# A change to a kernel

A Trainium2 kernel in Tile for eight cores. Each change is traced through the code before it is run; then its result is given, and at the end why.

## The inputs

From the reference program:

~~~python
kernel_name = 'mk_pixart_seq_d1_seqx_r4_5fe24f'
~~~

The reference program's inputs, by name, type and shape, before any split over the cores:

~~~text
x: bfloat16 [16, 256, 256]
cond_1024: bfloat16 [16, 256]
ctx_1024: bfloat16 [16, 256, 256]
L0_xcond_W_mod: bfloat16 [256, 1536]
L0_xcond_b_mod: bfloat16 [1536]
L0_xcond_W_qkv: bfloat16 [256, 768]
L0_xcond_b_qkv: bfloat16 [768]
L0_xcond_W_proj: bfloat16 [256, 256]
L0_xcond_b_proj: bfloat16 [256]
L0_xcond_W_qc: bfloat16 [256, 256]
L0_xcond_b_qc: bfloat16 [256]
L0_xcond_W_kvc: bfloat16 [256, 512]
L0_xcond_b_kvc: bfloat16 [512]
L0_xcond_W_cproj: bfloat16 [256, 256]
L0_xcond_b_cproj: bfloat16 [256]
L0_xcond_W_mlp1: bfloat16 [256, 1024]
L0_xcond_b_mlp1: bfloat16 [1024]
L0_xcond_W_mlp2: bfloat16 [1024, 256]
L0_xcond_b_mlp2: bfloat16 [256]
~~~

## The kernel

This version passes the check below.

~~~python
from concourse import mybir
from concourse.libnrt import PhysicalAddress
from concourse.masks import make_identity
from concourse.replica_groups import get_dma_mask_from_physical, logical_to_physical_core_id
ACT = mybir.ActivationFunctionType
ALU = mybir.AluOpType
AX = mybir.AxisListType
BF = mybir.dt.bfloat16
F32 = mybir.dt.float32
EPS = 1e-6
SAFE = 65536.0
W8 = ("core_a", "core_b", "hbm")
def input_shard_spec():
    return {
        "x": (W8, None, None),
        "cond_1024": (W8, None),
        "ctx_1024": (W8, None, None),
    }
def kernel(tc, ins, outs):
    nc = tc.nc
    out = outs[0]
    g = lambda n: ins["L0_xcond_" + n]
    with (
        tc.sbuf_pool(name="w", bufs=1) as wp,
        tc.psum_pool(name="ps", bufs=2) as pS,
        tc.psum_pool(name="pv", bufs=1) as pV,
        tc.psum_pool(name="pm", bufs=3) as pM,
    ):
        sb = lambda shape, dt, name: wp.tile(shape, dt, name=name)
        bank = lambda name: pM.tile([128, 2, 256], F32, name=name, tag="M")
        bankb = lambda name: pM.tile([128, 2, 512], BF, name=name, tag="M")
        big = lambda name: pS.tile([128, 2, 2, 256], F32, name=name, tag="S")
        xt = [sb([128, 2, 256], BF, f"x{b}") for b in range(2)]
        ct = [sb([128, 2, 256], BF, f"c{b}") for b in range(2)]
        rowsC = sb([4, 128], BF, "rowsC")
        rowsA = sb([18, 128], BF, "rowsA")
        rowsB = sb([14, 128], BF, "rowsB")
        brow = sb([128, 3, 256], BF, "brow")
        bgate = sb([128, 2, 256], BF, "bgate")
        nc.gpsimd.memset(bgate[:], 0.0)
        nc.gpsimd.memset(brow[:], 0.0)
        wmod = sb([128, 2, 1536], BF, "wmod")
        wqkv = sb([128, 2, 768], BF, "wqkv")
        wproj = sb([128, 2, 256], BF, "wproj")
        wqc = sb([128, 2, 256], BF, "wqc")
        wkvc = sb([128, 2, 512], BF, "wkvc")
        wcproj = sb([128, 2, 256], BF, "wcproj")
        wm1 = sb([128, 2, 1024], BF, "wm1")
        wm2 = sb([128, 8, 256], BF, "wm2")
        kc = lambda w: w.rearrange("(k p) n -> p k n", p=128)
        tok = lambda t, b: t[b].rearrange("(p j) d -> p j d", j=2)
        vec = lambda v: v.rearrange("(c p) -> c p", p=128)
        row = lambda v, lo: v[lo:lo + 256].unsqueeze(0)
        with tc.block(schedule_with_timeline_sim=True):
            nc.sync.dma_start(out=xt[0][:], in_=tok(ins["x"], 0))
            nc.scalar.dma_start(out=rowsC[:], in_=ins["cond_1024"].rearrange("b (k p) -> (b k) p", p=128))
            nc.scalar.preload_act_table_set("natural_log_exp_and_others")
            dma = nc.sync.dma_start
            dma(out=wmod[:, :, 0:512], in_=kc(g("W_mod"))[:, :, 0:512])
            dma(out=rowsA[0:12, :], in_=vec(g("b_mod")))
            dma(out=wqkv[:], in_=kc(g("W_qkv")))
            dma(out=rowsA[12:18, :], in_=vec(g("b_qkv")))
            dma(out=xt[1][:], in_=tok(ins["x"], 1))
            dma(out=wmod[:, :, 512:768], in_=kc(g("W_mod"))[:, :, 512:768])
            for i in range(2):
                dma(out=bgate[0:1, i, :], in_=row(g("b_mod"), 512 + 768 * i))
            dma(out=brow[0:1, 0, :], in_=row(g("b_proj"), 0))
            dma(out=wproj[:], in_=kc(g("W_proj")))
            dma(out=ct[0][:], in_=tok(ins["ctx_1024"], 0))
            dma(out=wkvc[:], in_=kc(g("W_kvc")))
            dma(out=rowsB[0:2, :], in_=vec(g("b_qc")))
            dma(out=rowsB[2:6, :], in_=vec(g("b_kvc")))
            dma(out=rowsB[6:14, :], in_=vec(g("b_mlp1")))
            dma(out=wqc[:], in_=kc(g("W_qc")))
            dma(out=ct[1][:], in_=tok(ins["ctx_1024"], 1))
            dma(out=wcproj[:], in_=kc(g("W_cproj")))
            dma(out=brow[0:1, 1, :], in_=row(g("b_cproj"), 0))
            dma(out=wmod[:, :, 768:1536], in_=kc(g("W_mod"))[:, :, 768:1536])
            dma(out=wm2[:], in_=kc(g("W_mlp2")))
            dma(out=brow[0:1, 2, :], in_=row(g("b_mlp2"), 0))
            dma(out=wm1[:], in_=kc(g("W_mlp1")))
            ident = sb([128, 128], BF, "ident")
            make_identity(nc, ident[:])
            ones = sb([128, 128], BF, "ones")
            nc.vector.memset(ones[:], 1.0)
            mhalf = sb([128, 2], F32, "mhalf")
            nc.gpsimd.memset(mhalf[:], -0.5)
            epsb = sb([128, 1], F32, "epsb")
            nc.vector.memset(epsb[:], EPS)
            vaug = {}
            for a in "sc":
                for b in range(2):
                    vaug[a, b] = sb([128, 2, 16, 17], BF, f"vaug{a}{b}")
                    nc.gpsimd.memset(vaug[a, b][:, :, :, 16:17], 1.0)
            blk8b = sb([128, 8], BF, "blk8b")
            blk8 = sb([128, 8], F32, "blk8")
            with nc.allow_low_precision("sums of 0/1 entries"):
                nc.vector.tensor_reduce(blk8b[:], ident[:].rearrange("p (h s) -> p h s", s=16), axis=AX.X, op=ALU.add)
            nc.vector.tensor_copy(blk8[:], blk8b[:])
            prod = sb([128, 4], F32, "prod")
            def stats(src, name, on_pool):
                st = sb([128, 2, 6], F32, name + "st")
                mv = sb([128, 2, 2], F32, name + "mv")
                rs = sb([128, 2], F32, name + "rs")
                for j in range(2):
                    nc.vector.bn_stats(st[:, j, :], src[:, j, :])
                for j in range(2):
                    nc.vector.bn_aggr(mv[:, j, :], st[:, j, :])
                if on_pool:
                    ve = sb([128, 2], F32, name + "ve")
                    nc.vector.tensor_scalar(ve[:], mv[:, :, 1], EPS, None, ALU.add)
                    nc.gpsimd.tensor_tensor(rs[:], ve[:], mhalf[:], ALU.pow)
                else:
                    lv = sb([128, 2], F32, name + "lv")
                    nc.scalar.activation(lv[:], mv[:, :, 1], ACT.Ln, bias=epsb[:])
                    nc.scalar.activation(rs[:], lv[:], ACT.Exp, scale=-0.5)
                return mv, rs
            def norm_T(src, name, xT, on_pool, eng, mod_b=None, on_act_T=False):
                mv, rs = stats(src, name, on_pool)
                xn = sb([128, 2, 256], BF, name + "xn")
                for j in range(2):
                    eng.tensor_scalar(xn[:, j, :], src[:, j, :], mv[:, j, 0:1], rs[:, j:j + 1], ALU.subtract, ALU.mult)
                yield
                tp = bankb(name + "tp")
                tpv = tp[:, 0, :].rearrange("p (c t) -> p c t", c=2)
                for c in range(2):
                    for j in range(2):
                        nc.tensor.transpose(tpv[:, c, j * 128:(j + 1) * 128], xn[:, j, c * 128:(c + 1) * 128], ident[:])
                if mod_b is None:
                    nc.vector.tensor_copy(xT[:], tpv)
                else:
                    i0, b = mod_b
                    for c in range(2):
                        if on_act_T and c:
                            nc.scalar.activation(xT[:, c, :], tpv[:, c, :], ACT.Identity, scale=mod[:, i0 + 2 + c, b:b + 1], bias=mod[:, i0 + c, b:b + 1])
                        else:
                            nc.vector.tensor_scalar(xT[:, c, :], tpv[:, c, :], mod[:, i0 + 2 + c, b:b + 1], mod[:, i0 + c, b:b + 1], ALU.mult, ALU.add)
                yield
            def chan_mm(ps, w, lo, xT):
                for k in range(2):
                    nc.tensor.matmul(ps, lhsT=w[:, k, lo:lo + 128], rhs=xT[:, k, :], start=k == 0, stop=k == 1)
            def tok_mm(ps, w, lo, xT, j, bias, nk=2):
                for k in range(nk):
                    nc.tensor.matmul(ps, lhsT=xT[:, k, j * 128:(j + 1) * 128], rhs=w[:, k, lo:lo + 256], start=k == 0, stop=bias is None and k == nk - 1)
                if bias is not None:
                    nc.tensor.matmul(ps, lhsT=ones[:], rhs=bias, start=False, stop=True)
            def copy(dst, src, on_act):
                if on_act:
                    nc.scalar.copy(dst, src)
                else:
                    nc.vector.tensor_copy(dst, src)
            def make_q(w, lo, xT, bcol, q, n, on_act):
                ps = bank(f"{n}qp")
                for m in range(2):
                    chan_mm(ps[:, m, :], w, lo + m * 128, xT)
                for m in range(2):
                    if on_act and m == 0:
                        nc.scalar.activation(q[:, m, :], ps[:, m, :], ACT.Identity, bias=bcol(m))
                    else:
                        nc.vector.tensor_scalar(q[:, m, :], ps[:, m, :], bcol(m), None, ALU.add)
                yield
            def make_k(w, lo, xT, k, n, on_act):
                ps = bank(f"{n}kp")
                for m in range(2):
                    chan_mm(ps[:, m, :], w, lo + m * 128, xT)
                copy(k[:], ps[:], on_act)
                yield
            def make_v(w, lo, xT, va, n, on_act):
                ps = bank(f"{n}vp")
                for j in range(2):
                    tok_mm(ps[:, j, :], w, lo, xT, j, None)
                copy(va[:, :, :, 0:16], ps[:].rearrange("p j (h d) -> p j h d", d=16), on_act)
                yield
            def sq_max(t, mx, n, eng, on_act=False):
                sq = sb([128, 2, 256], BF, n + "sq")
                if on_act:
                    nc.scalar.activation(sq[:], t[:], ACT.Square)
                else:
                    eng.tensor_tensor(sq[:], t[:], t[:], ALU.mult)
                yield
                ps = bank(n + "np")
                for i in range(4):
                    c, tt = i // 2, i % 2
                    nc.tensor.matmul(ps[:, 0, i * 8:i * 8 + 8], lhsT=sq[:, c, tt * 128:(tt + 1) * 128], rhs=blk8b[:], start=True, stop=True)
                nc.vector.tensor_reduce(mx, ps[:, 0, 0:32], axis=AX.X, op=ALU.max)
                yield
            def guard(n, ai, mx, k, ks, on_act):
                ps = bank(n + "pr")
                for i in range(2):
                    nc.tensor.matmul(ps[:, 0, i * 128:(i + 1) * 128], lhsT=mx[:, i:i + 1].to_broadcast([128, 128]), rhs=ident[:], start=True, stop=True)
                m2 = sb([128, 2], F32, n + "m2")
                rec = sb([128, 1], F32, n + "rec")
                nc.vector.tensor_reduce(m2[:], ps[:, 0, :].rearrange("p (i k) -> p i k", i=2), axis=AX.X, op=ALU.max)
                nc.vector.tensor_scalar(prod[:, ai:ai + 1], m2[:, 0:1], m2[:, 1:2], SAFE, ALU.mult, ALU.max)
                nc.vector.reciprocal(rec[:], prod[:, ai:ai + 1])
                nc.vector.tensor_scalar(rec[:], rec[:], SAFE, None, ALU.mult)
                for c in range(2):
                    if on_act and c:
                        nc.scalar.activation(ks[:, c, :], k[:, c, :], ACT.Copy, scale=rec[:])
                    else:
                        nc.vector.tensor_scalar(ks[:, c, :], k[:, c, :], rec[:], None, ALU.mult)
                yield
            def mask_q(qm, q, order):
                for h in range(8):
                    o = qm[:, :, h, :]
                    if order[h] == "a":
                        nc.scalar.activation(o, q[:], ACT.Copy, scale=blk8[:, h:h + 1])
                    else:
                        eng = nc.vector if order[h] == "v" else nc.gpsimd
                        eng.tensor_scalar(o, q[:], blk8[:, h:h + 1], None, ALU.mult)
                    if h % 4 == 3:
                        yield
            colsA = sb([128, 18], F32, "colsA")
            colsB = sb([128, 14], F32, "colsB")
            sl = sb([128, 2, 2], BF, "sl")
            mod = sb([128, 8, 2], F32, "mod")
            cA = lambda i: colsA[:, i:i + 1]
            cB = lambda i: colsB[:, i:i + 1]
            def mod_cols(i0, src0, name):
                ps = bank(name)
                pv = ps[:, 0, 0:8]
                for i in range(4):
                    for k in range(2):
                        nc.tensor.matmul(pv[:, 2 * i:2 * i + 2], lhsT=wmod[:, k, (src0 + i) * 128:(src0 + i + 1) * 128], rhs=sl[:, :, k], start=k == 0, stop=k == 1)
                nc.vector.tensor_tensor(mod[:, i0:i0 + 4, :], pv.rearrange("p (i b) -> p i b", b=2), colsA[:, src0:4 + src0].unsqueeze(2).to_broadcast([128, 4, 2]), ALU.add)
            def cond_path():
                pc = bankb("cc_ps")
                nc.tensor.transpose(pc[:, 0, 0:4], rowsC[:], ident[0:4, 0:4])
                cc = sb([128, 4], F32, "cc")
                cl = sb([128, 4], F32, "cl")
                ce = sb([128, 4], F32, "ce")
                nc.vector.tensor_scalar(cl[:], pc[:, 0, 0:4], -80.0, None, ALU.max)
                nc.scalar.activation(ce[:], cl[:], ACT.Exp, scale=-1.0)
                nc.vector.tensor_copy(cc[:], pc[:, 0, 0:4])
                nc.vector.tensor_scalar(ce[:], ce[:], 1.0, None, ALU.add)
                nc.vector.reciprocal(ce[:], ce[:])
                nc.vector.tensor_tensor(sl[:].rearrange("p b k -> p (b k)"), ce[:], cc[:], ALU.mult)
                ps = bankb("colsA_ps")
                nc.tensor.transpose(ps[:, 0, 0:18], rowsA[:], ident[0:18, 0:18])
                nc.vector.tensor_copy(colsA[:], ps[:, 0, 0:18])
                for i in (2, 8):
                    nc.vector.tensor_scalar(colsA[:, i:i + 2], colsA[:, i:i + 2], 1.0, None, ALU.add)
                mod_cols(0, 0, "modA")
            def colsB_path():
                pb = bankb("colsB_ps")
                ps = pb[:, 0, :]
                nc.tensor.transpose(ps[:, 0:14], rowsB[:], ident[0:14, 0:14])
                nc.vector.tensor_copy(colsB[:], ps[:, 0:14])
                yield
            sbc = sb([128, 2, 2, 128], BF, "sbc")
            def sbc_path():
                nc.gpsimd.tensor_copy(sbc[:], sl[:].unsqueeze(3).to_broadcast([128, 2, 2, 128]))
                yield
            wpg = [sb([128, 2, 256], BF, f"wpg{b}") for b in range(2)]
            wm2g = [sb([128, 8, 256], BF, f"wm2g{b}") for b in range(2)]
            bpg = [sb([128, 256], BF, f"bpg{b}") for b in range(2)]
            bm2g = [sb([128, 256], BF, f"bm2g{b}") for b in range(2)]
            def gate(b, lo, bi, w, wg, nk, bi2, bg_row, n):
                pb = bank(n)
                ps = pb[:, 0, :]
                for k in range(2):
                    nc.tensor.matmul(ps, lhsT=sbc[:, b, k, :], rhs=wmod[:, k, lo:lo + 256], start=k == 0, stop=False)
                nc.tensor.matmul(ps, lhsT=ones[:], rhs=bgate[:, bi, :], start=False, stop=True)
                gt = sb([128, 256], BF, n + "s")
                nc.vector.tensor_copy(gt[:], ps)
                for k in range(nk):
                    nc.gpsimd.tensor_tensor(wg[:, k, :], w[:, k, :], gt[:], ALU.mult)
                nc.gpsimd.tensor_tensor(bg_row[:], brow[:, bi2, :], gt[:], ALU.mult)
                yield
            def chain(*gens):
                for x in gens:
                    yield from x
            def weave(*gens):
                gens = list(gens)
                while gens:
                    for x in list(gens):
                        if next(x, "end") == "end":
                            gens.remove(x)
                        else:
                            yield
            def drain(x):
                for _ in x:
                    pass
            T = {}
            for b in range(2):
                for nm in ("sx", "tx", "ux", "vx", "sq", "sk", "cq", "ck", "so", "co", "sot", "cot", "sks", "cks"):
                    T[nm, b] = sb([128, 2, 256], BF, f"{nm}{b}")
                for nm in ("sqm", "cqm"):
                    T[nm, b] = sb([128, 2, 8, 256], BF, f"{nm}{b}")
                for nm in ("smx", "cmx"):
                    T[nm, b] = sb([128, 2], BF, f"{nm}{b}")
                for nm in ("x1", "x2"):
                    T[nm, b] = sb([128, 2, 256], F32, f"{nm}{b}")
            def self_prep(b):
                n = f"s{b}"
                a = b == 0
                yield from norm_T(xt[b], n, T["sx", b], not a, nc.vector, (0, b), a)
                yield from make_q(wqkv, 0, T["sx", b], lambda m: cA(12 + m), T["sq", b], n, a)
                yield from make_k(wqkv, 256, T["sx", b], T["sk", b], n, a)
                yield from weave(
                    chain(weave(sq_max(T["sq", b], T["smx", b][:, 0:1], n + "nq", nc.vector), sq_max(T["sk", b], T["smx", b][:, 1:2], n + "nk", nc.vector, a)),
                          guard(n, b, T["smx", b], T["sk", b], T["sks", b], a)),
                    mask_q(T["sqm", b], T["sq", b], "vavpavap" if a else "vvvvvvvp"))
                yield from make_v(wqkv, 512, T["sx", b], vaug["s", b], n, True)
            def ctx_prep(b):
                n = f"t{b}"
                yield from norm_T(ct[b], n, T["tx", b], True, nc.gpsimd)
                yield from make_k(wkvc, 0, T["tx", b], T["ck", b], n, False)
                yield from make_v(wkvc, 256, T["tx", b], vaug["c", b], n, False)
                yield from sq_max(T["ck", b], T["cmx", b][:, 1:2], n + "nk", nc.gpsimd)
            def post_self(b):
                n = f"u{b}"
                while ("s", b, 1) not in done:
                    yield
                ps = bank(f"{n}pp")
                for j in range(2):
                    tok_mm(ps[:, j, :], wpg[b], 0, T["sot", b], j, bpg[b][:])
                nc.vector.tensor_tensor(T["x1", b][:], ps[:], xt[b][:], ALU.add)
                yield
                yield from norm_T(T["x1", b], n, T["ux", b], True, nc.vector)
                yield from make_q(wqc, 0, T["ux", b], lambda m: cB(m), T["cq", b], n, False)
                yield from weave(
                    chain(sq_max(T["cq", b], T["cmx", b][:, 0:1], n + "nq", nc.vector), guard(n, 2 + b, T["cmx", b], T["ck", b], T["cks", b], False)),
                    mask_q(T["cqm", b], T["cq", b], "vvvvvvvp"))
            def post_cross(b):
                n = f"v{b}"
                while ("c", b, 1) not in done:
                    yield
                ps = bank(f"{n}pp")
                for j in range(2):
                    tok_mm(ps[:, j, :], wcproj, 0, T["cot", b], j, brow[:, 1, :])
                nc.vector.tensor_tensor(T["x2", b][:], ps[:], T["x1", b][:], ALU.add)
                yield
                yield from norm_T(T["x2", b], n, T["vx", b], True, nc.vector, (4, b))
            def finish_chunk(a, b, c, pv):
                n = f"f{a}{b}{c}"
                o = T[a + "o", b]
                pvv = pv[:, 0:272].rearrange("p (t h d) -> p t h d", t=2, d=17)
                rec = sb([128, 2, 8], F32, n + "rec")
                nc.vector.reciprocal(rec[:], pvv[:, :, :, 16])
                nc.vector.tensor_tensor(
                    o[:, :, c * 128:(c + 1) * 128].rearrange("p t (h d) -> p t h d", d=16),
                    pvv[:, :, :, 0:16], rec[:].unsqueeze(3).to_broadcast([128, 2, 8, 16]), ALU.mult)
                yield
                tb = bankb(n + "tp")
                tp = tb[:, 0, :]
                for t in range(2):
                    nc.tensor.transpose(tp[:, t * 128:(t + 1) * 128], o[:, t, c * 128:(c + 1) * 128], ident[:])
                bcol = cA(16 + c) if a == "s" else cB(4 + c)
                nc.vector.tensor_scalar(T[a + "ot", b][:, c, :], tp[:, 0:256], bcol, None, ALU.add)
                yield
            order = [("s", 0), ("s", 1), ("c", 0), ("c", 1)]
            tiles = [(a, b, c, hp) for a, b in order for c in range(2) for hp in range(4)]
            g_a = lambda: chain(sbc_path(), colsB_path(), gate(0, 512, 0, wproj, wpg[0], 2, 0, bpg[0], "ga0"), gate(1, 512, 0, wproj, wpg[1], 2, 0, bpg[1], "ga1"))
            g_m = lambda: chain(late_mod(), gate(0, 1280, 1, wm2, wm2g[0], 8, 2, bm2g[0], "gm0"), gate(1, 1280, 1, wm2, wm2g[1], 8, 2, bm2g[1], "gm1"))
            bg_for = {
                ("s", 0): lambda: weave(self_prep(1), chain(g_a(), ctx_prep(0))),
                ("s", 1): lambda: weave(post_self(0), ctx_prep(1)),
                ("c", 0): lambda: weave(post_self(1), g_m()),
                ("c", 1): lambda: post_cross(0),
            }
            def late_mod():
                mod_cols(4, 6, "modM")
                yield
            pvt = {}
            done = set()
            pend = []
            def do_pv(tl, P):
                a, b, c, hp = tl
                if hp == 0:
                    pvt[a, b, c] = pV.tile([128, 512], F32, name=f"pv{a}{b}{c}", tag="V")
                pv = pvt[a, b, c]
                for u in range(2):
                    hl = 2 * hp + u
                    for t in range(2):
                        for kk in range(2):
                            nc.tensor.matmul(pv[:, t * 136 + hl * 17:t * 136 + hl * 17 + 17], lhsT=P[:, kk, u, t * 128:(t + 1) * 128], rhs=vaug[a, b][:, kk, c * 8 + hl, :], start=kk == 0, stop=kk == 1)
                if hp == 3:
                    drain(finish_chunk(a, b, c, pv))
                    done.add((a, b, c))
            cond_path()
            drain(self_prep(0))
            for a, b in order:
                for tl in [t for t in tiles if t[:2] == (a, b)]:
                    _, _, c, hp = tl
                    S = big("S")
                    for kk in range(2):
                        nc.tensor.matmul(S[:, kk, :, :], lhsT=T[a + "ks", b][:, c, kk * 128:(kk + 1) * 128], rhs=T[a + "qm", b][:, c, 2 * hp:2 * hp + 2, :], start=True, stop=True)
                    P = wp.tile([128, 2, 2, 256], BF, name="P", tag="P", bufs=16)
                    nc.scalar.activation(P[:], S[:], ACT.Exp, scale=0.25)
                    pend.append((tl, P))
                bg = bg_for[a, b]()
                while len(pend) > 1:
                    do_pv(*pend.pop(0))
                    for _ in range(3):
                        next(bg, None)
                drain(bg)
            while pend:
                do_pv(*pend.pop(0))
            y = sb([128, 2, 2, 256], BF, "y")
            hT = [sb([128, 8, 256], BF, f"hT{b}") for b in range(2)]
            def mlp1(b):
                for i0 in (0, 4):
                    S = big(f"h{b}{i0}")
                    for i in range(4):
                        chan_mm(S[:, i // 2, i % 2, :], wm1, (i0 + i) * 128, T["vx", b])
                    for i in range(4):
                        nc.scalar.activation(hT[b][:, i0 + i, :], S[:, i // 2, i % 2, :], ACT.Gelu_apprx_tanh, bias=cB(6 + i0 + i))
            def mlp2(b):
                for j in range(2):
                    ps = bank(f"y{b}{j}")
                    tok_mm(ps[:, 0, :], wm2g[b], 0, hT[b], j, bm2g[b][:], nk=8)
                    nc.vector.tensor_tensor(y[:, b, j, :], ps[:, 0, :], T["x2", b][:, j, :], ALU.add)
            drain(post_cross(1))
            mlp1(0)
            mlp1(1)
            mlp2(0)
            mlp2(1)
        every = sb([128, 8, 1024], BF, "every")
        ov = out.rearrange("(r b) (p j) d -> p r b (j d)", r=8, p=128)
        ev = every[:].rearrange("p r (b f) -> p r b f", b=2)
        mine = y[:].rearrange("p b j d -> p (b j d)")
        with tc.collective(replica_groups=[list(range(8))], shared_outs=[every[:]], sems=7) as cc:
            for arm in tc.SwitchCoreId([mybir.EngineType.Pool, mybir.EngineType.SP]):
                r = arm.logical % 8
                phys = lambda i: PhysicalAddress.from_phys(logical_to_physical_core_id(arm.logical - r + i, arm.node_id_4))
                if r == 0:
                    cc.wait_entry_barrier(synchronizes=[])
                    nc.sync.dma_start(out=ov[:, 0], in_=y[:].rearrange("p b j d -> p b (j d)"))
                    for s in range(1, 8):
                        mask = get_dma_mask_from_physical(phys(s).phys, arm.pa.phys)
                        cc.wait_inc(cc.sems[s - 1], bin(mask).count("1"), acquire=[every[:, s]])
                        nc.sync.dma_start(out=ov[:, s], in_=ev[:, s])
                else:
                    dst = phys(0)
                    mask = get_dma_mask_from_physical(arm.pa.phys, dst.phys)
                    cc.remote_dma(every[:, r], mine, remote_sem=cc.sems[r - 1], pid=dst.pnc, routing_id=dst.rid, dma_engine_mask=mask)
~~~

## The check

Each version is built for the chip and then run in the instruction-level simulator with its race detector on. The run must end, and the outputs must be finite and agree with the reference within bounds. A version can fail by a data race, a semaphore race, a deadlock, NaN or inf, wrong values, a read of memory that it has not written, or a refusal by the build. The simulator fills memory that was never written with NaN and refuses most reads of bytes that still belong to an earlier tile. Tile gives a tile its slot at its first write; tiles of one tag take their slots in the order in which the code first writes them, while other ready work may be reordered; a deadlock over slots is found when the kernel is built.

## Change 1, to the kernel above

~~~diff
--- before.py
+++ after.py
@@ -24,16 +24,18 @@
         tc.sbuf_pool(name="w", bufs=1) as wp,
         tc.psum_pool(name="ps", bufs=2) as pS,
         tc.psum_pool(name="pv", bufs=1) as pV,
-        tc.psum_pool(name="pm", bufs=3) as pM,
+        tc.psum_pool(name="pm", bufs=2) as pM,
+        tc.psum_pool(name="pn", bufs=1) as pN,
     ):
         sb = lambda shape, dt, name: wp.tile(shape, dt, name=name)
-        bank = lambda name: pM.tile([128, 2, 256], F32, name=name, tag="M")
-        bankb = lambda name: pM.tile([128, 2, 512], BF, name=name, tag="M")
+        bank = lambda name, pool=None: (pool or pM).tile([128, 2, 256], F32, name=name, tag="M")
+        bankb = lambda name, pool=None: (pool or pM).tile([128, 2, 512], BF, name=name, tag="M")
         big = lambda name: pS.tile([128, 2, 2, 256], F32, name=name, tag="S")
         xt = [sb([128, 2, 256], BF, f"x{b}") for b in range(2)]
         ct = [sb([128, 2, 256], BF, f"c{b}") for b in range(2)]
         rowsC = sb([4, 128], BF, "rowsC")
-        rowsA = sb([18, 128], BF, "rowsA")
+        rowsM = sb([12, 128], BF, "rowsM")
+        rowsA = sb([6, 128], BF, "rowsA")
         rowsB = sb([14, 128], BF, "rowsB")
         brow = sb([128, 3, 256], BF, "brow")
         bgate = sb([128, 2, 256], BF, "bgate")
@@ -57,9 +59,9 @@
             nc.scalar.preload_act_table_set("natural_log_exp_and_others")
             dma = nc.sync.dma_start
             dma(out=wmod[:, :, 0:512], in_=kc(g("W_mod"))[:, :, 0:512])
-            dma(out=rowsA[0:12, :], in_=vec(g("b_mod")))
+            dma(out=rowsM[:], in_=vec(g("b_mod")))
             dma(out=wqkv[:], in_=kc(g("W_qkv")))
-            dma(out=rowsA[12:18, :], in_=vec(g("b_qkv")))
+            dma(out=rowsA[:], in_=vec(g("b_qkv")))
             dma(out=xt[1][:], in_=tok(ins["x"], 1))
             dma(out=wmod[:, :, 512:768], in_=kc(g("W_mod"))[:, :, 512:768])
             for i in range(2):
@@ -85,6 +87,9 @@
             nc.vector.memset(ones[:], 1.0)
             mhalf = sb([128, 2], F32, "mhalf")
             nc.gpsimd.memset(mhalf[:], -0.5)
+            warm = bank("warm", pN)
+            for i in range(44):
+                nc.tensor.matmul(warm[:, 0, 0:128], lhsT=ones[:], rhs=ones[:], start=True, stop=True)
             epsb = sb([128, 1], F32, "epsb")
             nc.vector.memset(epsb[:], EPS)
             vaug = {}
@@ -115,13 +120,13 @@
                     nc.scalar.activation(lv[:], mv[:, :, 1], ACT.Ln, bias=epsb[:])
                     nc.scalar.activation(rs[:], lv[:], ACT.Exp, scale=-0.5)
                 return mv, rs
-            def norm_T(src, name, xT, on_pool, eng, mod_b=None, on_act_T=False):
+            def norm_T(src, name, xT, on_pool, eng, mod_b=None, on_act_T=False, pool=None):
                 mv, rs = stats(src, name, on_pool)
                 xn = sb([128, 2, 256], BF, name + "xn")
                 for j in range(2):
                     eng.tensor_scalar(xn[:, j, :], src[:, j, :], mv[:, j, 0:1], rs[:, j:j + 1], ALU.subtract, ALU.mult)
                 yield
-                tp = bankb(name + "tp")
+                tp = bankb(name + "tp", pool)
                 tpv = tp[:, 0, :].rearrange("p (c t) -> p c t", c=2)
                 for c in range(2):
                     for j in range(2):
@@ -159,47 +164,42 @@
                     else:
                         nc.vector.tensor_scalar(q[:, m, :], ps[:, m, :], bcol(m), None, ALU.add)
                 yield
-            def make_k(w, lo, xT, k, n, on_act):
-                ps = bank(f"{n}kp")
+            def make_k(w, lo, xT, k, n, on_act, pool=None):
+                ps = bank(f"{n}kp", pool)
                 for m in range(2):
                     chan_mm(ps[:, m, :], w, lo + m * 128, xT)
                 copy(k[:], ps[:], on_act)
                 yield
-            def make_v(w, lo, xT, va, n, on_act):
-                ps = bank(f"{n}vp")
+            def make_v(w, lo, xT, va, n, on_act, pool=None):
+                ps = bank(f"{n}vp", pool)
                 for j in range(2):
                     tok_mm(ps[:, j, :], w, lo, xT, j, None)
                 copy(va[:, :, :, 0:16], ps[:].rearrange("p j (h d) -> p j h d", d=16), on_act)
                 yield
-            def sq_max(t, mx, n, eng, on_act=False):
-                sq = sb([128, 2, 256], BF, n + "sq")
-                if on_act:
-                    nc.scalar.activation(sq[:], t[:], ACT.Square)
-                else:
-                    eng.tensor_tensor(sq[:], t[:], t[:], ALU.mult)
-                yield
-                ps = bank(n + "np")
+            def head_max(sq, mx, n, pool=None):
+                ps = bank(n + "np", pool)
                 for i in range(4):
                     c, tt = i // 2, i % 2
                     nc.tensor.matmul(ps[:, 0, i * 8:i * 8 + 8], lhsT=sq[:, c, tt * 128:(tt + 1) * 128], rhs=blk8b[:], start=True, stop=True)
                 nc.vector.tensor_reduce(mx, ps[:, 0, 0:32], axis=AX.X, op=ALU.max)
                 yield
-            def guard(n, ai, mx, k, ks, on_act):
+            def sq_max(t, mx, n, eng, pool=None):
+                sq = sb([128, 2, 256], BF, n + "sq")
+                eng.tensor_tensor(sq[:], t[:], t[:], ALU.mult)
+                yield
+                yield from head_max(sq, mx, n, pool)
+            def guard(n, ai, mx, k, ks):
                 ps = bank(n + "pr")
-                for i in range(2):
+                for i in (1, 0):
                     nc.tensor.matmul(ps[:, 0, i * 128:(i + 1) * 128], lhsT=mx[:, i:i + 1].to_broadcast([128, 128]), rhs=ident[:], start=True, stop=True)
                 m2 = sb([128, 2], F32, n + "m2")
                 rec = sb([128, 1], F32, n + "rec")
                 nc.vector.tensor_reduce(m2[:], ps[:, 0, :].rearrange("p (i k) -> p i k", i=2), axis=AX.X, op=ALU.max)
                 nc.vector.tensor_scalar(prod[:, ai:ai + 1], m2[:, 0:1], m2[:, 1:2], SAFE, ALU.mult, ALU.max)
                 nc.vector.reciprocal(rec[:], prod[:, ai:ai + 1])
-                nc.vector.tensor_scalar(rec[:], rec[:], SAFE, None, ALU.mult)
-                for c in range(2):
-                    if on_act and c:
-                        nc.scalar.activation(ks[:, c, :], k[:, c, :], ACT.Copy, scale=rec[:])
-                    else:
-                        nc.vector.tensor_scalar(ks[:, c, :], k[:, c, :], rec[:], None, ALU.mult)
-                yield
+                last["ks", ai] = nc.vector.tensor_scalar(ks[:], k[:], rec[:], SAFE, ALU.mult, ALU.mult)
+                yield
+            last = {}
             def mask_q(qm, q, order):
                 for h in range(8):
                     o = qm[:, :, h, :]
@@ -210,19 +210,25 @@
                         eng.tensor_scalar(o, q[:], blk8[:, h:h + 1], None, ALU.mult)
                     if h % 4 == 3:
                         yield
-            colsA = sb([128, 18], F32, "colsA")
+            colsA = sb([128, 6], F32, "colsA")
             colsB = sb([128, 14], F32, "colsB")
             sl = sb([128, 2, 2], BF, "sl")
             mod = sb([128, 8, 2], F32, "mod")
             cA = lambda i: colsA[:, i:i + 1]
             cB = lambda i: colsB[:, i:i + 1]
-            def mod_cols(i0, src0, name):
-                ps = bank(name)
+            c1 = sb([1, 4, 2], BF, "c1")
+            nc.vector.memset(c1[:, 0:2], 0.0)
+            nc.vector.memset(c1[:, 2:4], 1.0)
+            def mod_cols(i0, src0, name, pool=None):
+                ps = bank(name, pool)
                 pv = ps[:, 0, 0:8]
                 for i in range(4):
+                    o = pv[:, 2 * i:2 * i + 2]
                     for k in range(2):
-                        nc.tensor.matmul(pv[:, 2 * i:2 * i + 2], lhsT=wmod[:, k, (src0 + i) * 128:(src0 + i + 1) * 128], rhs=sl[:, :, k], start=k == 0, stop=k == 1)
-                nc.vector.tensor_tensor(mod[:, i0:i0 + 4, :], pv.rearrange("p (i b) -> p i b", b=2), colsA[:, src0:4 + src0].unsqueeze(2).to_broadcast([128, 4, 2]), ALU.add)
+                        nc.tensor.matmul(o, lhsT=wmod[:, k, (src0 + i) * 128:(src0 + i + 1) * 128], rhs=sl[:, :, k], start=k == 0, stop=False)
+                    nc.tensor.matmul(o, lhsT=rowsM[:], rhs=ident[0:12, src0 + i:src0 + i + 1].to_broadcast([12, 2]), start=False, stop=False)
+                    nc.tensor.matmul(o, lhsT=ones[0:1, :], rhs=c1[:, i, :], start=False, stop=True)
+                last["mod", i0] = nc.vector.tensor_copy(mod[:, i0:i0 + 4, :], pv.rearrange("p (i b) -> p i b", b=2))
             def cond_path():
                 pc = bankb("cc_ps")
                 nc.tensor.transpose(pc[:, 0, 0:4], rowsC[:], ident[0:4, 0:4])
@@ -235,14 +241,12 @@
                 nc.vector.tensor_scalar(ce[:], ce[:], 1.0, None, ALU.add)
                 nc.vector.reciprocal(ce[:], ce[:])
                 nc.vector.tensor_tensor(sl[:].rearrange("p b k -> p (b k)"), ce[:], cc[:], ALU.mult)
-                ps = bankb("colsA_ps")
-                nc.tensor.transpose(ps[:, 0, 0:18], rowsA[:], ident[0:18, 0:18])
-                nc.vector.tensor_copy(colsA[:], ps[:, 0, 0:18])
-                for i in (2, 8):
-                    nc.vector.tensor_scalar(colsA[:, i:i + 2], colsA[:, i:i + 2], 1.0, None, ALU.add)
                 mod_cols(0, 0, "modA")
+                ps = bankb("colsA_ps", pN)
+                nc.tensor.transpose(ps[:, 0, 0:6], rowsA[:], ident[0:6, 0:6])
+                nc.scalar.copy(colsA[:], ps[:, 0, 0:6])
             def colsB_path():
-                pb = bankb("colsB_ps")
+                pb = bankb("colsB_ps", pN)
                 ps = pb[:, 0, :]
                 nc.tensor.transpose(ps[:, 0:14], rowsB[:], ident[0:14, 0:14])
                 nc.vector.tensor_copy(colsB[:], ps[:, 0:14])
@@ -256,7 +260,7 @@
             bpg = [sb([128, 256], BF, f"bpg{b}") for b in range(2)]
             bm2g = [sb([128, 256], BF, f"bm2g{b}") for b in range(2)]
             def gate(b, lo, bi, w, wg, nk, bi2, bg_row, n):
-                pb = bank(n)
+                pb = bank(n, pN)
                 ps = pb[:, 0, :]
                 for k in range(2):
                     nc.tensor.matmul(ps, lhsT=sbc[:, b, k, :], rhs=wmod[:, k, lo:lo + 256], start=k == 0, stop=False)
@@ -291,23 +295,52 @@
                     T[nm, b] = sb([128, 2], BF, f"{nm}{b}")
                 for nm in ("x1", "x2"):
                     T[nm, b] = sb([128, 2, 256], F32, f"{nm}{b}")
-            def self_prep(b):
-                n = f"s{b}"
-                a = b == 0
-                yield from norm_T(xt[b], n, T["sx", b], not a, nc.vector, (0, b), a)
-                yield from make_q(wqkv, 0, T["sx", b], lambda m: cA(12 + m), T["sq", b], n, a)
-                yield from make_k(wqkv, 256, T["sx", b], T["sk", b], n, a)
-                yield from weave(
-                    chain(weave(sq_max(T["sq", b], T["smx", b][:, 0:1], n + "nq", nc.vector), sq_max(T["sk", b], T["smx", b][:, 1:2], n + "nk", nc.vector, a)),
-                          guard(n, b, T["smx", b], T["sk", b], T["sks", b], a)),
-                    mask_q(T["sqm", b], T["sq", b], "vavpavap" if a else "vvvvvvvp"))
-                yield from make_v(wqkv, 512, T["sx", b], vaug["s", b], n, True)
+            def self_prep_0():
+                n, q, k = "s0", T["sq", 0], T["sk", 0]
+                yield from norm_T(xt[0], n, T["sx", 0], False, nc.vector, (0, 0), True)
+                pq = bank(f"{n}qp")
+                pk = bank(f"{n}kp")
+                for m in range(2):
+                    chan_mm(pq[:, m, :], wqkv, m * 128, T["sx", 0])
+                for m in range(2):
+                    chan_mm(pk[:, m, :], wqkv, 256 + m * 128, T["sx", 0])
+                qsq = sb([128, 2, 256], BF, n + "qsq")
+                ksq = sb([128, 2, 256], BF, n + "ksq")
+                for m in range(2):
+                    nc.vector.tensor_scalar(q[:, m, :], pq[:, m, :], cA(m), None, ALU.add)
+                for m in range(2):
+                    nc.scalar.activation(qsq[:, m, :], pq[:, m, :], ACT.Square, bias=cA(m))
+                nc.scalar.activation(ksq[:], pk[:], ACT.Square)
+                nc.scalar.copy(k[:], pk[:])
+                drain(head_max(qsq, T["smx", 0][:, 0:1], n + "nq", pN))
+                drain(head_max(ksq, T["smx", 0][:, 1:2], n + "nk"))
+                drain(guard(n, 0, T["smx", 0], k, T["sks", 0]))
+                drain(mask_q(T["sqm", 0], q, "vvvvavva"))
+                drain(make_v(wqkv, 512, T["sx", 0], vaug["s", 0], n, True))
+            def self_prep_1():
+                b, n = 1, "s1"
+                with tc.issue_after(last["mod", 0].ins):
+                    g0 = norm_T(xt[b], n, T["sx", b], True, nc.vector, (0, b), False)
+                    next(g0)
+                with tc.issue_after(last["ks", 0].ins):
+                    yield from g0
+                yield from make_q(wqkv, 0, T["sx", b], lambda m: cA(m), T["sq", b], n, False)
+                yield from make_k(wqkv, 256, T["sx", b], T["sk", b], n, False)
+                yield from sq_max(T["sk", b], T["smx", b][:, 1:2], n + "nk", nc.vector)
+                yield from sq_max(T["sq", b], T["smx", b][:, 0:1], n + "nq", nc.vector)
+                yield from guard(n, b, T["smx", b], T["sk", b], T["sks", b])
+                yield from mask_q(T["sqm", b], T["sq", b], "vvvvvvvv")
+                yield from make_v(wqkv, 512, T["sx", b], vaug["s", b], n, False)
             def ctx_prep(b):
                 n = f"t{b}"
-                yield from norm_T(ct[b], n, T["tx", b], True, nc.gpsimd)
-                yield from make_k(wkvc, 0, T["tx", b], T["ck", b], n, False)
-                yield from make_v(wkvc, 256, T["tx", b], vaug["c", b], n, False)
-                yield from sq_max(T["ck", b], T["cmx", b][:, 1:2], n + "nk", nc.gpsimd)
+                with tc.issue_after(last["ks", 0].ins):
+                    g0 = norm_T(ct[b], n, T["tx", b], True, nc.gpsimd, pool=pN)
+                    next(g0)
+                yield
+                yield from g0
+                yield from make_k(wkvc, 0, T["tx", b], T["ck", b], n, False, pN)
+                yield from make_v(wkvc, 256, T["tx", b], vaug["c", b], n, False, pN)
+                yield from sq_max(T["ck", b], T["cmx", b][:, 1:2], n + "nk", nc.gpsimd, pN)
             def post_self(b):
                 n = f"u{b}"
                 while ("s", b, 1) not in done:
@@ -320,8 +353,8 @@
                 yield from norm_T(T["x1", b], n, T["ux", b], True, nc.vector)
                 yield from make_q(wqc, 0, T["ux", b], lambda m: cB(m), T["cq", b], n, False)
                 yield from weave(
-                    chain(sq_max(T["cq", b], T["cmx", b][:, 0:1], n + "nq", nc.vector), guard(n, 2 + b, T["cmx", b], T["ck", b], T["cks", b], False)),
-                    mask_q(T["cqm", b], T["cq", b], "vvvvvvvp"))
+                    chain(sq_max(T["cq", b], T["cmx", b][:, 0:1], n + "nq", nc.vector), guard(n, 2 + b, T["cmx", b], T["ck", b], T["cks", b])),
+                    mask_q(T["cqm", b], T["cq", b], "vvvvvvvv"))
             def post_cross(b):
                 n = f"v{b}"
                 while ("c", b, 1) not in done:
@@ -346,7 +379,7 @@
                 tp = tb[:, 0, :]
                 for t in range(2):
                     nc.tensor.transpose(tp[:, t * 128:(t + 1) * 128], o[:, t, c * 128:(c + 1) * 128], ident[:])
-                bcol = cA(16 + c) if a == "s" else cB(4 + c)
+                bcol = cA(4 + c) if a == "s" else cB(4 + c)
                 nc.vector.tensor_scalar(T[a + "ot", b][:, c, :], tp[:, 0:256], bcol, None, ALU.add)
                 yield
             order = [("s", 0), ("s", 1), ("c", 0), ("c", 1)]
@@ -354,13 +387,13 @@
             g_a = lambda: chain(sbc_path(), colsB_path(), gate(0, 512, 0, wproj, wpg[0], 2, 0, bpg[0], "ga0"), gate(1, 512, 0, wproj, wpg[1], 2, 0, bpg[1], "ga1"))
             g_m = lambda: chain(late_mod(), gate(0, 1280, 1, wm2, wm2g[0], 8, 2, bm2g[0], "gm0"), gate(1, 1280, 1, wm2, wm2g[1], 8, 2, bm2g[1], "gm1"))
             bg_for = {
-                ("s", 0): lambda: weave(self_prep(1), chain(g_a(), ctx_prep(0))),
+                ("s", 0): lambda: weave(self_prep_1(), chain(g_a(), ctx_prep(0))),
                 ("s", 1): lambda: weave(post_self(0), ctx_prep(1)),
                 ("c", 0): lambda: weave(post_self(1), g_m()),
                 ("c", 1): lambda: post_cross(0),
             }
             def late_mod():
-                mod_cols(4, 6, "modM")
+                mod_cols(4, 6, "modM", pN)
                 yield
             pvt = {}
             done = set()
@@ -379,7 +412,7 @@
                     drain(finish_chunk(a, b, c, pv))
                     done.add((a, b, c))
             cond_path()
-            drain(self_prep(0))
+            drain(self_prep_0())
             for a, b in order:
                 for tl in [t for t in tiles if t[:2] == (a, b)]:
                     _, _, c, hp = tl
~~~

### Trace

1. Hunks in order.
 - Pools: `pm` goes from 3 to 2 bufs, and a new `pn` has bufs=1; `bank` and `bankb` take a pool, tag "M" in each.
 - `rowsA` [18,128] splits into `rowsM` [12,128] and `rowsA` [6,128], with their two DMAs.
 - `warm`: 44 matmuls into a `pN` bank.
 - `norm_T`, `make_k` and `make_v` gain a pool; `sq_max` is split into `head_max` plus a wrapper; `guard` swaps its matmul order and writes `ks` in one instruction, stored in `last["ks", ai]`.
 - `colsA` shrinks to 6 columns; a new tile `sb([1, 4, 2], BF, "c1")` gets two memsets; `mod_cols` adds bias and one by matmul and stores `last["mod", i0]`.
 - `cond_path`, `colsB_path`, `gate` and `late_mod` use `pN`.
 - `self_prep` becomes `self_prep_0` and `self_prep_1`; `ctx_prep` and `self_prep_1` use `tc.issue_after`.
 - Mask orders change; `cA(16 + c)` becomes `cA(4 + c)`.

2. PSUM space. `big` is 2·2·256·4 = 4096 bytes, two banks, times 2 bufs = 4. `pV` takes 1, `pM` 2, `pN` 1. The total is 8, and the Trainium skill's PSUM page gives 8 banks per partition. It fits exactly.

3. Rows and columns. `b_mod` has 1536/128 = 12 rows and `b_qkv` has 768/128 = 6, so both DMAs fill their tiles. Old columns 12..17 become 0..5: q uses `cA(m)` and v uses `cA(4 + c)`. The indices agree.

4. `mod_cols` arithmetic. For `src0 = 0`, i = 0..3 selects ident columns 0..3; for `src0 = 6`, columns 6..9, all under 12. The product of `rowsM[:]` with one identity column is row `src0+i` of the bias. `c1[:, i, :]` is 0 for i = 0, 1 and 1 for i = 2, 3, matching the old `for i in (2, 8)` additions. K is 128, 128, 12, 1, with matching K on both operands each time and all starting at partition 0. Does the next group's `start` spoil the last? It clears bits and not data, and group i is complete by then, so the sums stand.

5. `warm`. `ones` is written by `nc.vector.memset(ones[:], 1.0)` before it. The tile has no reader, so its release follows the 44th matmul, and `colsA_ps` then takes the only `pN` slot.

6. Do two `pM` slots suffice? The code order is cc_ps, modA, s0tp, pq, pk, s0nk, s0pr, s0vp. pq and pk are both live; s0nk needs one of them released. The readers of pq (`nc.vector.tensor_scalar(q...`, the two Square activations) precede it in the code and need only `colsA`, from `pN` after `warm`. `head_max(qsq, ..., pN)` follows `colsA_ps`. Later banks are each filled and read between two yields, so no later tile is held while another of its pool is wanted. PSUM slots make no cycle.

7. `issue_after` held open over a yield: `with tc.issue_after(last["ks", 0].ins): yield from g0`. After the first `next`, control goes to `sbc_path`, whose copy is on GpSimd; the next step of `self_prep_1` ends g0 and leaves the block. That is three `next` calls, one trip of the `pend` loop. `ctx_prep` contains no yield inside its block. The edges point to instructions traced earlier, so by themselves they are harmless.

8. `guard`: `tensor_scalar(ks[:], k[:], rec[:], SAFE, ALU.mult, ALU.mult)` gives k·rec·65536 as before, with one pointer and one immediate scalar. `last` is bound before `guard` first runs.

9. The names of the new SBUF tiles. `sb = lambda shape, dt, name: wp.tile(shape, dt, name=name)` passes no tag, so the given name must serve as tag: were all `sb` tiles under one tag in a pool of bufs=1, the passing kernel could not keep `xt`, `wmod` and the rest alive together. Are the new names unique? `rowsM`, `s0qsq` and `s0ksq` have no twin. `"c1"` does: `ct = [sb([128, 2, 256], BF, f"c{b}") for b in range(2)]` names its second tile `c1`. So `ct[1]` and the constant row share one slot of `w`.

10. The order on that slot. `dma(out=ct[1][:], ...)` writes first; `nc.vector.memset(c1[:, 0:2], 0.0)` comes later in the code. The tile `ct[1]` therefore takes the slot, and the memset needs its release, which depends on every accessor of `ct[1]`. These are in `ctx_prep(1)`: `bn_stats(st[:, j, :], src[:, j, :])` on Vector and the GpSimd `eng.tensor_scalar(xn...)`.

11. Can those readers be brought forward so that the slot comes free? The bn_stats need only the DMA's data, but they are traced inside `with tc.issue_after(last["ks", 0].ins)`, so each must follow the ks instruction of `guard` 0. That needs `T["sk", 0]`, which needs `T["sx", 0]`, made with `mod`, which `mod_cols(0, 0, "modA")` fills after the matmul with `rhs=c1[:, i, :]`. That matmul needs the memset. The circle is memset c1 → release of ct[1] → bn_stats(ct[1]) → ks 0 → sx 0 → mod → matmul on c1 → memset c1. No reordering opens it.

12. Remaining places. `mask_q` strings have 8 letters each. `qsq` squares the unrounded sum, which feeds only the guard. The two engines reading pq fall under Tile's same-bank ordering. Positional arguments of `sq_max`, `make_k` and `make_v` match their signatures.

13. Weighing. Arithmetic, PSUM slots and indices hold up. The one fault is the reused name `c1`, and its cycle exists on every schedule. It should be met when the kernel is built, as a deadlock over slots. The residual doubt is whether a name repeated in one pool really shares the slot; the use of `sb` throughout says so. The forecast is a deadlock.

Verdict before the run: it deadlocks (chance of passing: 8 in 100).

### Result

The version deadlocked.

~~~text
concourse.bass_interp.DeadlockException: Deadlock detected!
Tile c1_229 (needed by I-230, InstMemset from kernel.py::220) is waiting for a slot of tag 'c1' (without tag= or offset=, a tile's tag is its name) of pool 'w' (bufs=1); all of that tag's slots are held by c1_112.
If the tiles on a line above must be live at the same time, raise bufs= for their tag or give some of them another tag.
Core 0, ins I-296, InstMatmult from kernel.py::230 deadlocked waiting for instruction I-230, InstMemset from kernel.py::220 to complete in instruction I-296
Core 0, ins I-297, InstMatmult from kernel.py::228 deadlocked waiting for instruction I-296, InstMatmult from kernel.py::230 to start in instruction I-297
Core 0, ins I-298, InstMatmult from kernel.py::228 deadlocked waiting for instruction I-296, InstMatmult from kernel.py::230 to start in instruction I-298
Core 0, ins I-298, InstMatmult from kernel.py::228 deadlocked waiting for instruction I-297, InstMatmult from kernel.py::228 to start in instruction I-298
Core 0, ins I-299, InstMatmult from kernel.py::229 deadlocked waiting for instruction I-296, InstMatmult from kernel.py::230 to start in instruction I-299
Core 0, ins I-299, InstMatmult from kernel.py::229 deadlocked waiting for instruction I-298, InstMatmult from kernel.py::228 to start in instruction I-299
Core 0, ins I-300, InstMatmult from kernel.py::230 deadlocked waiting for instruction I-230, InstMemset from kernel.py::220 to complete in instruction I-300
Core 0, ins I-300, InstMatmult from kernel.py::230 deadlocked waiting for instruction I-296, InstMatmult from kernel.py::230 to start in instruction I-300
Core 0, ins I-300, InstMatmult from kernel.py::230 deadlocked waiting for instruction I-299, InstMatmult from kernel.py::229 to start in instruction I-300
Core 0, ins I-301, InstMatmult from kernel.py::228 deadlocked waiting for instruction I-296, InstMatmult from kernels/tile_o
~~~

## Trying a fix

Steps 9 to 11 found this fault. The message's `c1_229`, wanted by memset I-230, waits for tag `c1` of pool `w` (bufs=1), held by `c1_112`, which is `ct[1]`. Matmul I-296 waits for that memset. A repair can give the constant row a name of its own.

~~~diff
--- before.py
+++ after.py
@@ -217,5 +217,5 @@
             cA = lambda i: colsA[:, i:i + 1]
             cB = lambda i: colsB[:, i:i + 1]
-            c1 = sb([1, 4, 2], BF, "c1")
+            c1 = sb([1, 4, 2], BF, "plus1")
             nc.vector.memset(c1[:, 0:2], 0.0)
             nc.vector.memset(c1[:, 2:4], 1.0)
~~~

With the tag `plus1` the memset waits for no release, so the matmul on the constant row can run and `mod` fills. The new slot costs a few bytes per partition of SBUF. PSUM stays at eight banks. The remaining risk is a second fault behind the first: a cycle through the single `pN` slot, or an `issue_after` edge that meets a slot wait. The recount of code order shows neither, so a pass is likely. Chance of passing: 88 in 100.

The patched version passed the check.

The run confirms the rename for this check; the patched version was not run on a chip. It cures the fault: the row and `ct[1]` no longer share a slot, no order is added, and all of change 1 stays. It gives up no overlap, only a small slot of pool `w`. The code shows no other place to mend. The remaining hunks passed together, and none of them was tested alone.

## Why change 1 failed

The rule is in the message: "without tag= or offset=, a tile's tag is its name". A pool with `bufs=1` gives each tag one slot, unless the tile's own call gives another `bufs=`, as that of `P` does. `sb` passes neither `tag=` nor `bufs=`, so two of its tiles that must be live together need different names. Before the change `ct[1]` alone used its tag, and the bias row and the added ones needed no tile of their own in `mod_cols`.

On a chip. The build stops while the instructions are being ordered, so no program exists and nothing reaches a chip.

The trace in hindsight. Step 9 decided it, by comparing the new name with `f"c{b}"`; steps 10 and 11 followed the slot to the cycle. One inexact place: step 10 says of every accessor of `ct[1]` "These are in `ctx_prep(1)`". The DMA that writes `ct[1]` is an accessor too, and it lies outside; the readers are there.

Step 9 inferred the tag rule from the passing code, and step 13 left it as the residual doubt; the message settles it. The link through `issue_after` in step 11 rests on the code, since the printed part of the message shows only the memset, the slot holder and the matmuls. The patched version, differing in one name, bears out the clearing of PSUM slots in step 6 for this check.

To carry over. When a change adds a tile to a pool whose tiles get their tag from their name, compare the new name with every existing one, f-string names expanded. Where the tag has one slot, a match makes the later tile wait for the last access of the earlier one. That deadlocks only where such an access itself depends on the later tile, as the readers of `ct[1]` do here.
